# A change to a kernel

A Trainium2 kernel in Tile. Each change is traced through the code before it is run; then its result is given, and at the end why.

## The reference

~~~python
import numpy as np
import jax
import jax.numpy as jnp
def _softmax(x, axis=-1):
    return jax.nn.softmax(x, axis=axis)
def _gelu(x):
    return jax.nn.gelu(x, approximate=True)
def _silu(x):
    return jax.nn.silu(x)
def _sigmoid(x):
    return jax.nn.sigmoid(x)
def _layernorm(x, axis=-1, eps=1e-5):
    m = jnp.mean(x, axis=axis, keepdims=True)
    v = jnp.var(x, axis=axis, keepdims=True)
    return (x - m) / jnp.sqrt(v + eps)
def _scatter_add(tgt, idx, src, axis=0):
    return tgt.at[idx].add(src)
def _segment_sum(src, seg, n):
    return jax.ops.segment_sum(src, seg, n)
kernel_name = 'mk_adj_preln_d2_adj_512_089c84'
def setup_inputs(seed: int = 0):
    np.random.seed(seed)
    _w = jnp.asarray
    def _rec_inputs():
        import jax
        import jax.numpy as jnp
        _gk = jax.random.key(seed)
        x = -0.0005207 + 1.001 * jax.random.normal(jax.random.fold_in(_gk, 1), (4096, 512), jnp.float32)
        _w = (1.0 + jnp.arange(4096, dtype=jnp.float32)) ** -0.5
        _w = _w / _w.mean()
        _pij = jnp.clip(0.00195312 * _w[:, None] * _w[None, :], 0.0, 1.0)
        _a = jax.random.uniform(jax.random.fold_in(_gk, 2), (4096, 4096)) < _pij
        _a = jnp.logical_or(_a, jnp.swapaxes(_a, -1, -2))
        _a = jnp.logical_or(_a, jnp.eye(4096, dtype=bool))
        _af = _a.astype(jnp.float32)
        _af = _af * jax.random.uniform(jax.random.fold_in(_gk, 3), (4096, 4096), jnp.float32, 0.05, 5.41998)
        adj = _af
        return x, adj
    x, adj = _rec_inputs()
    def _L0_gnn_setup():
        import jax, jax.numpy as jnp
        import numpy as np
        N = 4096
        DIM_IN = 512
        DIM_Q = 512
        DIM_K = 512
        N_GRAPHS = 32
        key = jax.random.key(seed)
        ks = jax.random.split(key, 9)
        x = jax.random.normal(ks[0], (N, DIM_IN), dtype=jnp.float32)
        b = jax.random.normal(ks[1], (N, N), dtype=jnp.float32)
        edge_encoding = jax.random.normal(ks[2], (N, N), dtype=jnp.float32)
        ptr = jnp.arange(N_GRAPHS + 1, dtype=jnp.int64) * (N // N_GRAPHS)
        s_in = 1.0 / np.sqrt(DIM_IN)
        Wq = jax.random.normal(ks[3], (DIM_Q, DIM_IN), dtype=jnp.float32) * s_in
        bq = jnp.zeros((DIM_Q,), dtype=jnp.float32)
        Wk = jax.random.normal(ks[4], (DIM_K, DIM_IN), dtype=jnp.float32) * s_in
        bk = jnp.zeros((DIM_K,), dtype=jnp.float32)
        Wv = jax.random.normal(ks[5], (DIM_K, DIM_IN), dtype=jnp.float32) * s_in
        bv = jnp.zeros((DIM_K,), dtype=jnp.float32)
        return {'x': x, 'b': b, 'edge_encoding': edge_encoding, 'ptr': ptr, 'Wq': Wq, 'bq': bq, 'Wk': Wk, 'bk': bk, 'Wv': Wv, 'bv': bv}
    _L0_gnn_all = _L0_gnn_setup()
    _L0_gnn_in = {k: v for k, v in _L0_gnn_all.items() if k in ('ptr', 'Wq', 'bq', 'Wk', 'bk', 'Wv', 'bv', )}
    del _L0_gnn_all
    def _L1_gnn_setup():
        import jax, jax.numpy as jnp
        import numpy as np
        N = 4096
        IN = 512
        H = 8
        D = 64
        EDGE_PROB = 0.01
        key = jax.random.key(seed)
        kx, ka, kw, ko, kd = jax.random.split(key, 5)
        x = jax.random.normal(kx, (N, IN), dtype=jnp.float32)
        adj = (jax.random.uniform(ka, (N, N)) < EDGE_PROB).astype(jnp.float32)
        adj = jnp.maximum(adj, jnp.eye(N, dtype=jnp.float32))
        W = jax.random.normal(kw, (H, IN, D), dtype=jnp.float32) * (1.0 / np.sqrt(IN))
        a_origin = jax.random.normal(ko, (H, D), dtype=jnp.float32) * 0.1
        a_dst = jax.random.normal(kd, (H, D), dtype=jnp.float32) * 0.1
        return {'x': x, 'adj': adj, 'W': W, 'a_origin': a_origin, 'a_dst': a_dst}
    _L1_gnn_all = _L1_gnn_setup()
    _L1_gnn_in = {k: v for k, v in _L1_gnn_all.items() if k in ('W', 'a_origin', 'a_dst', )}
    del _L1_gnn_all
    return {
        "x": x,
        "adj": adj,
        "L0_gnn_ptr": _L0_gnn_in["ptr"],
        "L0_gnn_Wq": _L0_gnn_in["Wq"],
        "L0_gnn_bq": _L0_gnn_in["bq"],
        "L0_gnn_Wk": _L0_gnn_in["Wk"],
        "L0_gnn_bk": _L0_gnn_in["bk"],
        "L0_gnn_Wv": _L0_gnn_in["Wv"],
        "L0_gnn_bv": _L0_gnn_in["bv"],
        "L1_gnn_W": _L1_gnn_in["W"],
        "L1_gnn_a_origin": _L1_gnn_in["a_origin"],
        "L1_gnn_a_dst": _L1_gnn_in["a_dst"],
    }
def reference(x, adj, L0_gnn_ptr, L0_gnn_Wq, L0_gnn_bq, L0_gnn_Wk, L0_gnn_bk, L0_gnn_Wv, L0_gnn_bv, L1_gnn_W, L1_gnn_a_origin, L1_gnn_a_dst):
    import jax
    import jax.numpy as jnp
    def _L0_gnn_ref(x, b, edge_encoding, ptr, Wq, bq, Wk, bk, Wv, bv):
        import jax, jax.numpy as jnp
        import numpy as np
        N = 4096
        DIM_IN = 512
        DIM_Q = 512
        DIM_K = 512
        N_GRAPHS = 32
        n = x.shape[0]
        graph_id = jnp.searchsorted(ptr, jnp.arange(n), side='right') - 1
        mask = graph_id[:, None] == graph_id[None, :]
        query = x @ Wq.T + bq
        key = x @ Wk.T + bk
        value = x @ Wv.T + bv
        scale = 1.0 / jnp.sqrt(jnp.float32(query.shape[-1]))
        a = jnp.where(mask, query @ key.T * scale, 0.0)
        scores = (a + b + edge_encoding) * jnp.where(mask, 1.0, -1000000.0)
        softmax = jax.nn.softmax(scores, axis=-1) * mask
        return softmax @ value
    def _L1_gnn_ref(x, adj, W, a_origin, a_dst):
        import jax, jax.numpy as jnp
        import numpy as np
        N = 4096
        IN = 512
        H = 8
        D = 64
        EDGE_PROB = 0.01
        mx = jnp.einsum('nf,hfd->hnd', x, W)
        s_i = jnp.einsum('hnd,hd->hn', mx, a_origin)
        t_j = jnp.einsum('hnd,hd->hn', mx, a_dst)
        logits = s_i[:, :, None] + t_j[:, None, :]
        neg_inf = jnp.finfo(logits.dtype).min
        masked = jnp.where(adj[None] > 0, logits, neg_inf)
        attn = jax.nn.softmax(masked, axis=-1)
        out_h = jnp.einsum('hij,hjd->hid', attn, mx)
        return jnp.transpose(out_h, (1, 0, 2)).reshape(N, H * D)
    h = jnp.maximum(_layernorm(x, axis=-1), 0.0)
    x = x + _L0_gnn_ref(h, adj, adj, L0_gnn_ptr, L0_gnn_Wq, L0_gnn_bq, L0_gnn_Wk, L0_gnn_bk, L0_gnn_Wv, L0_gnn_bv)
    h = jnp.maximum(_layernorm(x, axis=-1), 0.0)
    x = x + _L1_gnn_ref(h, adj, L1_gnn_W, L1_gnn_a_origin, L1_gnn_a_dst)
    return x
~~~

## The kernel

This version passes the check below. Parts that the changes do not touch are left out, as marked.

~~~python
from contextlib import ExitStack
import concourse.bass as bass
import concourse.tile as tile
from concourse import mybir
from concourse.bass import ds, ts
from concourse.masks import make_identity
from concourse._compat import with_exitstack
F32 = mybir.dt.float32
F32R = mybir.dt.float32r
BF16 = mybir.dt.bfloat16
FP8 = mybir.dt.float8e4
I32 = mybir.dt.int32
AF = mybir.ActivationFunctionType
ALU = mybir.AluOpType
AX = mybir.AxisListType
PSUM = bass.MemoryType.PSUM
DRAM = bass.MemoryType.DRAM
P = 128
N = 4096
D = 512
NT = N // P
KC = D // P
H = 8
HD = D // H
NH = N // 2
G = 2
BY = 4
B = 32
NW = NT // BY
HW = D // 2
WX = D + H
ES = D
EC = ES + H
CB = 3
CW1 = 174
EW = CB * CW1
NEG = -1.0e6
EPS = 1e-5
SCALE = float(D) ** -0.5
BIG_T = 40.0
AB = 7
MIXED = NT // 2
AHEAD = 8
LO = 8
E_MIN, E_MAX = 4.3e-18, 2.3e17
S_MIN, S_MAX = 1e-15, 1e30
ACCEPT = 1.5e-18
# ... lines 48 to 63 left out
):
    nc = tc.nc
    NPTR = ptr.shape[1]
    const = ctx.enter_context(tc.tile_pool(name="const", bufs=1))
    dram = ctx.enter_context(tc.tile_pool(name="dram", bufs=1, space=DRAM))
    small = ctx.enter_context(tc.tile_pool(name="small", bufs=4))
    a_d = dram.tile([NT, P, N // BY], F32, name="a_d")
    hT_d = dram.tile([NW, P, P // B, KC * P], F32, name="hT_d")
    x1_d = dram.tile([NT, P, D], F32, name="x1_d")
    ident = const.tile([P, P], F32, name="ident")
    make_identity(nc, ident)
    one = const.tile([P, 1], F32, name="one")
    nc.gpsimd.memset(one, 1.0)
    neghalf = const.tile([P, 1], F32, name="neghalf")
    nc.gpsimd.memset(neghalf, -0.5)
    bq_sb = const.tile([P, KC], F32, name="bq_sb")
    nc.scalar.dma_start(bq_sb, bq)
    bk_sb = const.tile([P, KC], F32, name="bk_sb")
    nc.scalar.dma_start(bk_sb, bk)
    bv_sb = const.tile([P, D], F32, name="bv_sb")
    rs_all = const.tile([P, NT], F32, name="rs_all")
    e_all = const.tile([P, NT, H], F32, name="e_all")
    den_all = const.tile([P, NT], F32, name="den_all")
    held = const.tile([P, 7], F32, name="held")
    bad_i = const.tile([1, 1], I32, name="bad_i")
    def load_adj(pool, k):
        a = pool.tile([P, NH], F32, name="a")
        nc.sync.dma_start(a, adj[ts(k // 2, P), ts(k % 2, NH)])
        return a
    def moments(src):
        stats = small.tile([P, 6], F32, name="stats")
        nc.vector.bn_stats(stats, src)
        mv = small.tile([P, 2], F32, name="mv")
        nc.vector.bn_aggr(mv, stats)
        ve = small.tile([P, 1], F32, name="ve")
        nc.gpsimd.tensor_scalar(ve, mv[:, 1:2], EPS, None, ALU.add)
        rstd = small.tile([P, 1], F32, name="rstd")
        nc.gpsimd.tensor_tensor(rstd, ve, neghalf, ALU.pow)
        return mv[:, 0:1], rstd
    def norm(src, hn, of=None):
        mean, rstd = of or moments(src)
        nc.vector.tensor_scalar(hn, src, mean, rstd, ALU.subtract, ALU.mult)
    def relu_T(ps_pool, hn, dst):
        pt = ps_pool.tile([P, KC, P], F32, name="pt")
        for k in range(KC):
            nc.tensor.transpose(pt[:, k, :], hn[:, ts(k, P)], ident)
        nc.scalar.activation(dst, pt, AF.Relu)
    def mask_bytes(a8, a, h):
        half = ts(h, NW // 2)
        a8v = a8.rearrange("p (u c q b) -> p u c b q", c=NW, q=B, b=BY)[:, :, half]
        order = ("p (c b u q) -> p u c b q", "p (c u b q) -> p u c b q")[h]
        av = a.rearrange(order, c=NW // 2, b=BY, q=B)
        for u in range(P // B):
            nc.vector.tensor_scalar(
                a8v[:, u], av[:, u], 0.0, None, ALU.is_gt, saturate=False
            )
    def load_weight(pool, src, name, pieces=1, **kw):
        t = pool.tile([P, KC, D], F32, name=name, **kw)
        n = KC // pieces
        for k in range(0, KC, n):
            nc.sync.dma_start(
                t[:, k : k + n], src[k * P : (k + n) * P].rearrange("(k p) m -> p k m", p=P)
            )
        return t
    def load_w1(pool, tmp):
        w = pool.tile([P, KC, WX], F32, name="w1x")
        nc.sync.dma_start(w[:, :, :D], w1.rearrange("(k p) m -> p k m", p=P))
        a_sb = tmp.tile([P, D], F32, name="a_sb", bufs=1)
        nc.sync.dma_start(a_sb, a_dst.to_broadcast([P, D]))
        for k in range(KC):
            wa = tmp.tile([P, D], F32, name="wa", bufs=1)
            nc.vector.tensor_tensor(wa, w[:, k, :D], a_sb, ALU.mult)
            nc.vector.tensor_reduce(
                w[:, k, D:], wa.rearrange("p (h d) -> p h d", d=HD), AX.X, ALU.add
            )
        return w
    def fold(sb, tmp, work, ps_t, ps_p):
        wkT_sb = load_weight(tmp, wkT, "wkT_sb", KC, tag="lo")
        wqT_sb = load_weight(tmp, wqT, "wqT_sb", KC, tag="lo")
        def spread_bias(b):
            pp = ps_p.tile([P, D], F32, name="pp")
            for k in range(KC):
                nc.tensor.matmul(
                    pp[:, ts(k, P)], b[:, k : k + 1].to_broadcast([P, P]), ident,
                    start=True, stop=True,
                )
            row = work.tile([P, D], F32, name="b_row", tag="hn")
            nc.scalar.copy(row, pp)
            return row
        nat = []
        for n, wT in enumerate((wkT_sb, wqT_sb)):
            w = tmp.tile([P, KC, D], F32, name=f"w{n}", tag="lo")
            for k in range(KC):
                pt = ps_t.tile([P, KC, P], F32, name="pt")
                for m in range(KC):
                    nc.tensor.transpose(pt[:, m, :], wT[:, k, ts(m, P)], ident)
                nc.scalar.copy(w[:, :, ts(k, P)], pt)
                if n == 0 and k == 0:
                    rows = [spread_bias(b) for b in (bk_sb, bq_sb)]
            nat.append(w)
        wk, wq = nat
        m_sb = sb.tile([P, KC, D], F32, name="m_sb")
        c_sb = sb.tile([P, KC], F32, name="c_sb")
        u_col = sb.tile([P, KC], F32, name="u_col")
        u_sb = sb.tile([P, D], F32, name="u_sb")
        z_sb = sb.tile([P, 1], F32, name="z_sb")
        for dst, wT, row in ((u_col, wqT_sb, rows[0]), (c_sb, wkT_sb, rows[1])):
            for k in range(KC):
                wb = work.tile([P, D], BF16, name="wb", tag="hu", bufs=1)
                nc.vector.scalar_tensor_tensor(
                    wb, wT[:, k, :], SCALE, row, ALU.mult, ALU.mult, accum_out=dst[:, k : k + 1]
                )
        zk = sb.tile([P, KC], F32, name="zk")
        zp = sb.tile([P, 1], F32, name="zp")
# ... lines 178 to 180 left out
        for m in range(KC):
            if m == 2:
                pp = ps_p.tile([P, D], F32, name="pp")
                for k in range(KC):
                    nc.tensor.matmul(
                        pp[:, ts(k, P)], u_col[:, k : k + 1].to_broadcast([P, P]), ident,
                        start=True, stop=True,
                    )
                nc.scalar.copy(u_sb, pp)
                pp = ps_p.tile([P, D], F32, name="pp")
                nc.tensor.matmul(pp[:, :1], zp.to_broadcast([P, P]), one, start=True, stop=True)
                nc.scalar.copy(z_sb, pp[:, :1])
            pp = ps_p.tile([P, D], F32, name="pp")
            for k in range(KC):
                nc.tensor.matmul(
                    pp, wq[:, k, ts(m, P)], wk[:, k, :], start=(k == 0), stop=(k == KC - 1)
                )
            nc.scalar.mul(m_sb[:, m, :], pp, SCALE)
        return m_sb, c_sb, u_sb, z_sb
    def split(e, dst):
        e3 = e.rearrange("p (c w) -> p c w", c=CB)
        nc.scalar.copy(dst[:, :, 0, :], e3)
        nc.gpsimd.tensor_sub(dst[:, :, 1, :], e3, dst[:, :, 0, :].bitcast(F32))
    def load_row(pool, i):
        row = pool.tile([P, D], F32, name="row1")
        nc.sync.dma_start(row, x1_d[ds(i, 1)].rearrange("o p d -> (o p) d"))
        return row
    def project1(ps_m, hT, w1x):
        pm = [ps_m.tile([P, D], F32, name="pp") for _ in range(2)]
        for g, n in ((1, HW + H), (0, HW)):
            for k in range(KC):
                nc.tensor.matmul(
                    pm[g][:, :n], hT[:, k, :], w1x[:, k, g * HW : g * HW + n],
                    start=(k == 0), stop=(k == KC - 1),
                )
        return pm
    def weigh(e, pm):
        for g in (1, 0):
            nc.vector.tensor_tensor(
                e[:, ts(g, HW)].rearrange("p (h d) -> p h d", d=HD),
                pm[g][:, :HW].rearrange("p (h d) -> p h d", d=HD),
                e[:, ES + g * H // 2 : ES + (g + 1) * H // 2, None].to_broadcast([P, H // 2, HD]),
                ALU.mult,
            )
    def load_mask(sb, i):
        mw = sb.tile([P, P // B, N // BY // (P // B)], F32, name="mw", bufs=1)
        for q in (0, 1, 2, 3):
            nc.sync.dma_start(
                mw[ts(q, B)],
                a_d[ds(i, 1), :, ts(q, mw.shape[2])].rearrange("o (u p) w -> (o p) u w", p=B),
            )
        at8 = sb.tile([P, NW, P, BY], FP8, name="at8", bufs=1)
# ... lines 233 to 238 left out
        at = sb.tile([P, NT, P], F32R, name="at")
        nc.vector.tensor_copy(
            at.rearrange("p (c b) q -> p c b q", b=BY), at8.rearrange("p c q b -> p c b q")
        )
        return at
    def product(pg, at, part, j, c):
        nc.tensor.matmul(
            pg[:, : 2 * CW1], at[:, j, :], part(j)[:, c].rearrange("p s w -> p (s w)"),
            start=(j == 0), stop=(j == NT - 1),
        )
    def aggregate(sb, ps_g, i, part):
        at = load_mask(sb, i)
        pg = ps_g.tile([P, CB, 512], F32, name="pg")
        for j in range(NT):
            for c in range(CB):
                product(pg[:, c], at, part, j, c)
        tot = sb.tile([P, EW], F32, name="tot")
        tot3 = tot.rearrange("p (c w) -> p c w", c=CB)
        nc.scalar.copy(tot3, pg[:, :, :CW1])
        nc.vector.tensor_tensor(tot3, tot3, pg[:, :, CW1 : 2 * CW1], ALU.add)
        return tot
    def scaled(num, r):
        v = num.rearrange("p (h d) -> p h d", d=HD)
        nc.vector.tensor_tensor(v, v, r[:, :, None].to_broadcast([P, r.shape[1], HD]), ALU.mult)
    def graphs_are_tiles(sb):
        ptr_i = sb.tile([1, NPTR], I32, name="ptr_i", tag="row3", bufs=1)
        nc.sync.dma_start(ptr_i, ptr)
        ptr_f = sb.tile([1, NPTR], F32, name="ptr_f", bufs=1)
        nc.vector.tensor_copy(ptr_f, ptr_i)
        ends_i = sb.tile([1, NT, 2], I32, name="ends_i", bufs=1)
        nc.gpsimd.iota(ends_i, pattern=[[P, NT], [P - 1, 2]], base=0, channel_multiplier=0)
        ends = sb.tile([1, NT, 2], F32, name="ends", bufs=1)
        nc.vector.tensor_copy(ends, ends_i)
        ge = sb.tile([1, NT, 2], F32, name="ge", bufs=1)
        for t0 in range(0, NT, 4):
            cmp = sb.tile([1, 8, NPTR], F32, name="cmp", bufs=1)
            nc.vector.tensor_tensor(
                cmp,
                ends[:, t0 : t0 + 4].rearrange("p t e -> p (t e)")[:, :, None].to_broadcast(
                    [1, 8, NPTR]
                ),
                ptr_f[:, None, :].to_broadcast([1, 8, NPTR]),
                ALU.is_ge,
            )
# ... lines 283 to 285 left out
        same = sb.tile([1, NT], F32, name="same", bufs=1)
        nc.vector.tensor_tensor(same, ge[:, :, 0], ge[:, :, 1], ALU.is_equal)
        later = sb.tile([1, NT - 1], F32, name="later", bufs=1)
        nc.vector.tensor_tensor(later, ge[:, 1:, 0], ge[:, : NT - 1, 1], ALU.is_gt)
        good = sb.tile([1, 2], F32, name="good", bufs=1)
        nc.vector.tensor_reduce(good[:, 0:1], same, AX.X, ALU.min)
        nc.vector.tensor_reduce(good[:, 1:2], later, AX.X, ALU.min)
        nc.vector.tensor_tensor(held[0:1, 6:7], good[:, 0:1], good[:, 1:2], ALU.mult)
    w1x = None
    parts = []
    with ExitStack() as straight:
        lo = straight.enter_context(tc.tile_pool(name="lo", bufs=LO // 2))
        with ExitStack() as prep:
            pool1 = prep.enter_context(tc.tile_pool(name="l1", bufs=1, side="right"))
            sb2 = prep.enter_context(tc.tile_pool(name="sb2", bufs=2, side="right"))
            ps_t = prep.enter_context(tc.tile_pool(name="ps_t0", bufs=3, space=PSUM))
            ps_p = prep.enter_context(tc.tile_pool(name="ps_p0", bufs=4, space=PSUM))
            def part_tile(pool, j):
                if j >= LO:
                    return pool.tile([P, CB, 2, CW1], F32R, name=f"part{j}")
                if j % 2 == 0:
                    two.append(pool.tile([P, 2, CB, 2, CW1], F32R, name=f"part{j}", tag="lo"))
                return two[-1][:, j % 2]
            two = []
            def normed1(i):
                row = sb2.tile([P, D], F32, name="row1")
                nc.sync.dma_start(row, x1_d[i])
                norm(row, row)
                hT = sb2.tile([P, KC, P], F32, name="hT1")
                relu_T(ps_t, row, hT)
                return hT
            def weights(i, pm):
                e = sb2.tile([P, EW], F32, name="e")
                nc.gpsimd.memset(e[:, EC:], 1.0)
                nc.scalar.activation(e[:, ES:EC], pm[1][:, HW : HW + H], AF.Exp)
                nc.gpsimd.tensor_copy(e_all[:, i, :], e[:, ES:EC])
                return e
            def finish(e, pm, part):
                weigh(e, pm)
                split(e, part)
                parts.append(part)
            def prepare(i, hT, part):
                pm = project1(ps_p, hT, w1x)
                finish(weights(i, pm), pm, part)
            with (
                tc.tile_pool(name="adj0", bufs=AB, side="right") as ap,
                tc.tile_pool(name="w0", bufs=1, side="right") as wp,
                tc.tile_pool(name="sb0", bufs=2, side="right") as sb,
                tc.tile_pool(name="ps_s0", bufs=1, space=PSUM) as ps_s,
            ):
                def normed(g):
                    hT = sb.tile([P, KC, G * P], F32, name="hT")
                    r = sb.tile([P, G], F32, name="r", bufs=3)
                    hns = []
                    for t in range(G):
                        hn = sb.tile([P, D], F32, name="hn")
                        norm(xg[g][:, t, :], hn)
                        relu_T(ps_t, hn, hT[:, :, ts(t, P)])
                        hns.append(hn)
                    for t, hn in enumerate(hns):
                        hu = sb.tile([P, D], BF16, name="hu", bufs=1)
                        nc.vector.scalar_tensor_tensor(
                            hu, hn, 0.0, u_sb, ALU.max, ALU.mult, accum_out=r[:, t : t + 1]
                        )
                    nc.gpsimd.tensor_scalar(r, r, z_sb, None, ALU.add)
                    return hT, r
                def queries(hT):
                    gT = sb.tile([P, KC, G * P], F32, name="gT")
                    for m in range(KC):
                        pp = ps_p.tile([P, D], F32, name="pp")
                        for k in range(KC):
                            nc.tensor.matmul(
                                pp[:, : G * P], m_sb[:, k, ts(m, P)], hT[:, k, :],
                                start=(k == 0), stop=(k == KC - 1),
                            )
                        nc.scalar.activation(
                            gT[:, m, :], pp[:, : G * P], AF.Identity, bias=c_sb[:, m : m + 1]
                        )
                    return gT
                def values(hT, t):
                    pp = ps_p.tile([P, D], F32, name="pp")
                    for k in range(KC):
                        nc.tensor.matmul(
                            pp, hT[:, k, ts(t, P)], wv[:, k, :], start=(k == 0), stop=(k == KC - 1)
                        )
                    v = sb.tile([P, D], F32, name="v", bufs=4)
                    nc.vector.tensor_add(v, pp, bv_sb)
                    return v
                def read(i, diag, sums):
                    a8 = sb.tile([P, N], FP8, name="a8", bufs=3)
                    n = 1
                    for h in range(2):
# ... lines 378 to 381 left out
                        if 0 <= own < NH:
                            nc.gpsimd.tensor_copy(diag, a[:, ds(own, P)])
                            pieces = ((0, own), (own + P, NH))
                        for c0, c1 in pieces:
                            if c0 < c1:
                                junk = sb.tile([P, NH], BF16, name="junk", bufs=1)
# ... lines 388 to 394 left out
                        if 2 * i + h + AB < 2 * NT:
                            aa[2 * i + h + AB] = load_adj(ap, 2 * i + h + AB)
                    return n
                def seen():
                    return (
                        sb.tile([P, G, P], F32, name="diag", bufs=3),
                        [small.tile([P, 4], F32, name="sums", bufs=8) for _ in range(G)],
                        [],
                    )
                def scores(g, hT, gT, r, diag, sums, counts):
                    pss = ps_s.tile([P, G, P], F32, name="pss")
                    for t in range(G):
                        for k in range(KC):
                            nc.tensor.matmul(
                                pss[:, t, :], gT[:, k, ts(t, P)], hT[:, k, ts(t, P)],
                                start=(k == 0), stop=(k == KC - 1),
                            )
                    s = sb.tile([P, G, P], F32, name="s")
                    nc.vector.scalar_tensor_tensor(s, diag, 2.0, pss, ALU.mult, ALU.add)
                    for t in range(G):
# ... lines 415 to 420 left out
                        nc.vector.reciprocal(rsum, rsum)
                    return s
                def turned(s):
                    ps = ps_s.tile([P, G, P], F32, name="pss")
                    for t in range(G):
                        nc.tensor.transpose(ps[:, t, :], s[:, t, :], ident)
                    sT = sb.tile([P, G, P], F32, name="sT")
                    nc.scalar.copy(sT, ps)
                    return sT
                def attend(sT, v, g, t):
                    i = G * g + t
                    po = ps_p.tile([P, D], F32, name="pp")
                    nc.tensor.matmul(po, sT[:, t, :], v, start=True, stop=True)
                    x1 = sb.tile([P, D], F32, name="x1")
                    nc.vector.scalar_tensor_tensor(
                        x1, po, rs_all[:, i : i + 1], xg[g][:, t, :], ALU.mult, ALU.add
                    )
                    nc.scalar.dma_start(x1_d[i], x1)
                def load_pair(g):
                    xg[g] = sb.tile([P, G, D], F32, name="xg", bufs=3)
                    nc.sync.dma_start(
                        xg[g], x[g * G * P : (g + 1) * G * P, :].rearrange("(t p) d -> p t d", p=P)
                    )
                NG = NT // G
                xg, aa = {}, {}
                m_sb, c_sb, u_sb, z_sb = fold(wp, lo, sb, ps_t, ps_p)
                load_pair(0)
                wv = load_weight(wp, wvT, "wv")
# ... lines 449 to 462 left out
                for g in range(NG):
# ... lines 464 to 469 left out
                    def look_on(t):
                        if not last:
                            i = G * (g + 1) + t
                            nlook[2].append(read(i, nlook[0][:, t, :], nlook[1][t]))
                    def prepare_on(now):
                        if now:
                            i = len(ahead)
                            ahead.append(normed1(i))
                            if i:
                                prepare(i - 1, ahead[i - 1], part_tile(lo, i - 1))
                    s = scores(g, hT, gT, r, *look)
                    prepare_on(last)
                    if not last:
                        ngT = queries(nhT)
                    sT = turned(s)
                    prepare_on(3 <= g and g % 2)
                    nvs = []
                    for t in range(G):
                        look_on(t)
                        attend(sT, vs[t], g, t)
                        prepare_on(last and t == 0)
                        if not last:
                            nvs.append(values(nhT, t))
# ... lines 493 to 496 left out
            hi = straight.enter_context(
                tc.tile_pool(name="hi", bufs=1, reuse_waits="tile")
            )
            sb4 = prep.enter_context(
                tc.tile_pool(name="sb4p", bufs=2, side="right", reuse_waits="tile")
            )
            sb5 = prep.enter_context(
                tc.tile_pool(name="sb5p", bufs=2, side="right", reuse_waits="tile")
            )
            rows, of, blocks, hTs = {}, {}, {}, {}
            def load(i):
                if i < NT:
                    name, bufs = ("rowm", 5) if i >= MIXED else ("rown", 3)
                    rows[i] = sb4.tile([P, D], F32, name=name, bufs=bufs)
                    nc.sync.dma_start(rows[i], x1_d[i])
            def turn(i):
                c, b = divmod(i, BY)
                if b == 0:
                    blocks[c] = sb4.tile([P, P // B, KC, BY, B], F32, name="blocks")
                nc.vector.transpose(
                    blocks[c][:, :, :, b], rows[i].rearrange("p (k q f) -> p q k f", k=KC, f=B)
                )
                if b == BY - 1:
                    nc.sync.dma_start(hT_d[c], blocks[c].rearrange("p q k b r -> p q (k b r)"))
            def move(c):
                hT = sb5.tile([P, P // B, KC, P], F32, name="hT4")
                for q in range(P // B):
                    nc.sync.dma_start(
                        hT[ts(q, B)].rearrange("p u k m -> p u (k m)"),
                        hT_d[c, :, q].rearrange("(u f) w -> f u w", f=B),
                    )
                for u in range(BY):
                    hTs[c * BY + u] = hT[:, u]
            E = mybir.EngineType
            with tc.manual_schedule(engines={E.DVE, E.Activation, E.Pool, E.SP}):
                n = len(ahead) - 1
                hTs[n] = ahead[n]
                before = None
                for i in (1, 2):
                    load(n + i)
                for i in range(MIXED, n + AHEAD + 2):
                    load(i)
                norm(rows[n + 1], rows[n + 1])
                for i in range(n, NT):
                    far, near = i + AHEAD, i + 2
                    near_in = near < MIXED
                    far_in = MIXED <= far < NT
                    if near + 1 < MIXED:
                        load(near + 1)
                    load(far + 2)
                    if MIXED <= far - 1 < NT:
                        turn(far - 1)
                    if (far - 2) % BY == BY - 1 and MIXED <= far - 2 < NT:
                        move((far - 2) // BY)
                    if far_in:
                        of[far] = moments(rows[far])
                    if near_in:
                        of[near] = moments(rows[near])
                    if i + 1 < MIXED:
                        hTs[i + 1] = sb2.tile([P, KC, P], F32, name="hT1")
                        relu_T(ps_t, rows[i + 1], hTs[i + 1])
                    pm = project1(ps_p, hTs[i], w1x)
                    if before:
                        finish(*before)
                    if near_in:
                        norm(rows[near], rows[near], of[near])
                    if far_in:
                        norm(rows[far], rows[far], of[far])
                    before = (weights(i, pm), pm, part_tile(lo if i < LO else hi, i))
                    if far_in:
                        nc.scalar.activation(rows[far], rows[far], AF.Relu)
                finish(*before)
        sb3 = straight.enter_context(
            tc.tile_pool(name="sb3", bufs=2, side="right", reuse_waits="tile")
        )
        ps_g = straight.enter_context(tc.tile_pool(name="ps_g3", bufs=2, space=PSUM))
        nc.gpsimd.memset(held, 1.0)
        def hold(n, src, bound, op):
            ok = sb3.tile([P, NT * H], F32, name="ok", bufs=1)
            ok = ok[:, : src.shape[1]]
            nc.vector.tensor_scalar(ok, src, bound, None, op)
            nc.vector.tensor_reduce(held[:, n : n + 1], ok, AX.X, ALU.min)
        def heads_rest(tot):
            r = small.tile([P, H], F32, name="r")
            nc.vector.tensor_scalar(r, tot[:, ES:EC], 1e-30, None, ALU.max)
            nc.vector.reciprocal(r, r)
            return r
        for i in range(NT - 1):
            row = sb3.tile([P, D], F32, name="row3", bufs=1)
            nc.sync.dma_start(row, x1_d[i])
            tot = aggregate(sb3, ps_g, i, lambda j: parts[j])
            nc.gpsimd.tensor_copy(den_all[:, i : i + 1], tot[:, ES : ES + 1])
            r = heads_rest(tot)
            num = tot[:, :D]
            scaled(num, r)
            nc.gpsimd.tensor_add(num, num, row)
            nc.scalar.dma_start(out[ts(i, P), :], num)
            if i == 1:
                graphs_are_tiles(sb3)
# ... lines 596 to 604 left out
        row = sb3.tile([P, D], F32, name="row3", bufs=1)
        nc.sync.dma_start(row, x1_d[i])
        at = load_mask(sb3, i)
        ps_l = straight.enter_context(tc.tile_pool(name="ps_l3", bufs=2, space=PSUM))
        tot = sb3.tile([P, EW], F32, name="tot")
        rb = sb3.tile([P, EW], F32, name="tot")
        for c in (CB - 1, 0, 1):
            if c == 1:
                pg = ps_g.tile([P, CB, 512], F32, name="pg")[:, 0]
            else:
                pg = ps_l.tile([P, 512], F32, name="pl")
            for j in range(NT):
                product(pg, at, lambda j: parts[j], j, c)
            part = tot[:, ts(c, CW1)]
            nc.scalar.copy(part, pg[:, :CW1])
            nc.vector.tensor_tensor(part, part, pg[:, CW1 : 2 * CW1], ALU.add)
            if c == CB - 1:
                r = heads_rest(tot)
                nc.vector.tensor_scalar(held[:, 5:6], tot[:, ES : ES + 1], 0.0, None, ALU.is_gt)
                all_held = small.tile([P, 1], F32, name="all_held")
                nc.vector.tensor_reduce(all_held, held, AX.X, ALU.min)
                nc.vector.tensor_copy(
                    rb[:, :D].rearrange("p (h d) -> p h d", d=HD),
                    r[:, :, None].to_broadcast([P, H, HD]),
                )
            if c == 0:
                pt = ps_g.tile([P, CB, 512], F32, name="pg")[:, 0, :P]
                nc.tensor.transpose(pt[:1, :], all_held, ident)
                least = small.tile([1, 1], F32, name="least")
                nc.vector.tensor_reduce(least, pt[:1, :], AX.X, ALU.min)
                nc.vector.tensor_scalar(bad_i, least, 1.0, None, ALU.is_lt)
            here = slice(c * CW1, min((c + 1) * CW1, D))
            nc.vector.tensor_tensor(tot[:, here], tot[:, here], rb[:, here], ALU.mult)
            nc.vector.tensor_tensor(tot[:, here], tot[:, here], row[:, here], ALU.add)
            nc.scalar.dma_start(out[ts(i, P), here], tot[:, here])
    bad = nc.values_load(bad_i[0:1, 0:1], min_val=0, max_val=1)
    with tc.If(bad > 0, label="general"):
        qT_d = dram.tile([NT, P, KC, P], F32, name="qT_d")
        kT_d = dram.tile([P, KC, N], F32, name="kT_d")
        v_d = dram.tile([P, NT, D], F32, name="v_d")
        gid_d = dram.tile([NT, P], F32, name="gid_d")
        with (
            tc.tile_pool(name="w0e", bufs=1) as wp,
            tc.tile_pool(name="sb0e", bufs=2) as sb,
            tc.tile_pool(name="ps_t0e", bufs=2, space=PSUM) as ps_t,
            tc.tile_pool(name="ps_p0e", bufs=2, space=PSUM) as ps_p,
        ):
            ptr_i = wp.tile([P, NPTR], I32, name="ptr_i")
            nc.sync.dma_start(ptr_i, ptr.to_broadcast([P, NPTR]))
            ptr_f = wp.tile([P, NPTR], F32, name="ptr_f")
            nc.vector.tensor_copy(ptr_f, ptr_i)
            pos_i = wp.tile([P, NT], I32, name="pos_i")
            nc.gpsimd.iota(pos_i, pattern=[[P, NT]], base=0, channel_multiplier=1)
            pos = wp.tile([P, NT], F32, name="pos")
            nc.vector.tensor_copy(pos, pos_i)
            cmp = wp.tile([P, NT, NPTR], F32, name="cmp")
            nc.vector.tensor_tensor(
                cmp, pos[:, :, None].to_broadcast([P, NT, NPTR]),
                ptr_f[:, None, :].to_broadcast([P, NT, NPTR]), ALU.is_ge,
            )
            gid = wp.tile([P, NT], F32, name="gid")
            nc.vector.tensor_reduce(gid, cmp, AX.X, ALU.add)
            pg = ps_t.tile([P, KC, P], F32, name="pt")
            nc.tensor.transpose(pg[:NT, 0, :], gid, ident)
            gT = sb.tile([NT, P], F32, name="gT")
# ... lines 670 to 674 left out
            with tc.For_i(0, NT, 1) as i:
                row = sb.tile([P, D], F32, name="row")
                nc.sync.dma_start(row, x[ds(i * P, P), :])
                hT = sb.tile([P, KC, P], F32, name="hT")
                norm(row, row)
                relu_T(ps_t, row, hT)
                for dst_d, w, b in ((qT_d, wq, bq_sb), (kT_d, wk, bk_sb)):
                    dst = sb.tile([P, KC, P], F32, name="qk")
                    for m in range(KC):
                        pp = ps_p.tile([P, D], F32, name="pp")
                        for k in range(KC):
                            nc.tensor.matmul(
                                pp[:, :P], w[:, k, ts(m, P)], hT[:, k, :],
                                start=(k == 0), stop=(k == KC - 1),
                            )
# ... lines 690 to 696 left out
                pp = ps_p.tile([P, D], F32, name="pp")
# ... lines 698 to 701 left out
                v = sb.tile([P, D], F32, name="v")
                nc.vector.tensor_add(v, pp, bv_sb)
                nc.sync.dma_start(v_d[:, ds(i, 1), :].rearrange("p o d -> p (o d)"), v)
        CW = 512
        with (
            tc.tile_pool(name="c1", bufs=1) as cp,
            tc.tile_pool(name="sb1", bufs=2) as sb,
            tc.tile_pool(name="ps_t1", bufs=2, space=PSUM) as ps_t,
            tc.tile_pool(name="ps_s1", bufs=2, space=PSUM) as ps_s,
            tc.tile_pool(name="ps_o1", bufs=1, space=PSUM) as ps_o,
        ):
            gid_b = cp.tile([P, N], F32, name="gid_b")
# ... lines 714 to 716 left out
            with tc.For_i(0, NT, 1) as i:
                a = sb.tile([P, N], F32, name="a")
                nc.sync.dma_start(a, adj[ds(i * P, P), :])
                qT = sb.tile([P, KC, P], F32, name="qT1")
                nc.sync.dma_start(qT, qT_d[ds(i, 1)].rearrange("o p k n -> (o p) k n"))
                mine = small.tile([P, 1], F32, name="mine")
                nc.sync.dma_start(mine, gid_d[ds(i, 1)].rearrange("o (p u) -> (o p) u", u=1))
                same = cp.tile([P, N], BF16, name="same1")
                nc.vector.tensor_scalar(same, gid_b, mine, None, ALU.is_equal)
                for c in range(N // CW):
                    kT = sb.tile([P, KC, CW], F32, name="kT1")
                    nc.sync.dma_start(kT, kT_d[:, :, ts(c, CW)])
                    pss = ps_s.tile([P, CW], F32, name="pss1")
# ... lines 730 to 734 left out
                    qk = sb.tile([P, CW], F32, name="qk")
                    nc.vector.scalar_tensor_tensor(qk, pss, SCALE, sm, ALU.mult, ALU.mult)
                    nc.vector.scalar_tensor_tensor(qk, ac, 2.0, qk, ALU.mult, ALU.add)
                    f = sb.tile([P, CW], F32, name="f")
                    nc.vector.tensor_scalar(f, sm, 1.0 - NEG, NEG, ALU.mult, ALU.add)
                    nc.vector.tensor_tensor(ac, qk, f, ALU.mult)
                nmax = small.tile([P, 1], F32, name="nmax")
                nc.vector.tensor_reduce(nmax, a, AX.X, ALU.max, negate=True)
                rsum = small.tile([P, 1], F32, name="rsum")
# ... lines 744 to 746 left out
                po = ps_o.tile([P, D], F32, name="po1")
                for c in range(N // CW):
                    v = sb.tile([P, CW // P, D], F32, name="v1")
                    nc.sync.dma_start(v, v_d[:, ts(c, CW // P), :])
                    pt = ps_t.tile([P, KC, P], F32, name="pt")
                    for u in range(CW // P):
                        nc.tensor.transpose(pt[:, u, :], a[:, ds(c * CW + u * P, P)], ident)
                    sT = sb.tile([P, CW // P, P], F32, name="sT1")
# ... lines 755 to 760 left out
                row = sb.tile([P, D], F32, name="row")
# ... lines 762 to 764 left out
        with (
            tc.tile_pool(name="l1e", bufs=1) as pool1,
            tc.tile_pool(name="ps_t3", bufs=1, space=PSUM) as ps_t,
        ):
            parts_e = pool1.tile([P, NT, CB, 2, CW1], F32R, name="parts_e")
            with tc.tile_pool(name="w1e", bufs=1) as sb:
                w1x = load_w1(pool1, sb)
            t_all = pool1.tile([P, NT, H], F32, name="t_all")
            hsum = pool1.tile([P, NT, KC], F32, name="hsum")
            mx_sum = pool1.tile([P, D], F32, name="mx_sum")
            done = pool1.tile([P, NT, H], F32, name="done")
            nc.vector.memset(done, 0.0)
            shift = pool1.tile([P, H], F32, name="shift")
            levels_i = pool1.tile([1, 1], I32, name="levels_i")
            with tc.tile_pool(name="ps_m3", bufs=2, space=PSUM) as ps_m:
                with tc.tile_pool(name="sb3e", bufs=2) as sb, tc.For_i(0, NT, 1) as i:
                    hT = sb.tile([P, KC, P], F32, name="hT1")
# ... lines 782 to 791 left out
                hs = small.tile([P, KC], F32, name="hs")
                nc.vector.tensor_reduce(hs, hsum.rearrange("p t k -> p k t"), AX.X, ALU.add)
                pm = ps_m.tile([P, D], F32, name="pp")
# ... lines 795 to 800 left out
            mm = small.tile([P, 2, H], F32, name="mm")
# ... lines 802 to 804 left out
            pt = ps_t.tile([P, KC, P], F32, name="pt")
            nc.tensor.transpose(pt[: 2 * H, 0, :], mm.rearrange("p a h -> p (a h)"), ident)
            mcol = small.tile([2 * H, 1], F32, name="mcol")
            nc.vector.tensor_reduce(mcol, pt[: 2 * H, 0, :], AX.X, ALU.max)
            pb = ps_t.tile([P, KC, P], F32, name="pt")
# ... lines 810 to 814 left out
            span = small.tile([P, H], F32, name="span")
            nc.vector.tensor_tensor(span, shift, pb[:, 0, H : 2 * H], ALU.add)
            levels = small.tile([P, 1], F32, name="levels")
# ... lines 818 to 823 left out
            with tc.For_i(0, n_levels, 1):
                with (
                    tc.tile_pool(name="sb4", bufs=2) as sb,
                    tc.tile_pool(name="ps_m4", bufs=2, space=PSUM) as ps_m,
                ):
                    def level_rows(i, row):
                        hT = sb.tile([P, KC, P], F32, name="hT1")
# ... lines 831 to 833 left out
                        te = small.tile([P, H], F32, name="te")
                        nc.vector.tensor_tensor(te, pm[1][:, HW : HW + H], shift, ALU.subtract)
                        nc.vector.tensor_scalar(te, te, 0.0, None, ALU.min)
                        e = sb.tile([P, EW], F32, name="e")
# ... lines 838 to 843 left out
                    with tc.For_i(MIXED, NT, BY) as i:
                        for u in range(BY):
                            row = sb.tile([P, D], F32, name="row1")
# ... lines 847 to 852 left out
                with (
                    tc.tile_pool(name="sb5", bufs=1) as sb,
                    tc.tile_pool(name="ps_g5", bufs=1, space=PSUM) as ps_g,
                    tc.For_i(0, NT, 1) as i,
                ):
                    sofar = sb.tile([P, D], F32, name="sofar")
                    nc.sync.dma_start(sofar, out[ds(i * P, P), :])
                    tot = aggregate(sb, ps_g, i, lambda j: parts_e[:, j])
                    alone = small.tile([P, 1], F32, name="alone")
                    nc.vector.tensor_scalar(alone, tot[:, EC : EC + 1], 0.0, None, ALU.is_equal)
                    n_alone = small.tile([P, 1], F32, name="n_alone")
                    nc.vector.tensor_scalar(n_alone, alone, float(N), None, ALU.mult)
                    den = small.tile([P, H], F32, name="den")
# ... lines 866 to 869 left out
                    take = small.tile([P, H], F32, name="take")
# ... lines 871 to 873 left out
                    r = small.tile([P, H], F32, name="r")
# ... lines 875 to 883 left out
):
# ... lines 885 to 902 left out
    for name, v in ins.items():
        v = np.ascontiguousarray(v)
        arrays[name] = v
        args.append(
            nc.dram_tensor(name, v.shape, mybir.dt.from_np(v.dtype), kind="ExternalInput").ap()
        )
    args.append(nc.dram_tensor("out", (N, D), F32, kind="ExternalOutput").ap())
# ... lines 910 to 914 left out
~~~

## The check

Each version is built for the chip and then run in the instruction-level simulator with its race detector on. The run must end, and the outputs must be finite and agree with the reference within bounds. A version can fail by a data race, a semaphore race, a deadlock, NaN or inf, wrong values, a read of memory that it has not written, or a refusal by the build. The simulator fills memory that was never written with NaN and refuses most reads of bytes that still belong to an earlier tile. Tile gives a tile its slot at its first write; tiles of one tag take their slots in the order in which the code first writes them, while other ready work may be reordered; a deadlock over slots is found when the kernel is built.

## Change 1, to the kernel above

~~~diff
--- before.py
+++ after.py
@@ -197,10 +197,14 @@
                 )
             nc.scalar.mul(m_sb[:, m, :], pp, SCALE)
         return m_sb, c_sb, u_sb, z_sb
-    def split(e, dst):
+    def split(e, dst, later=False):
         e3 = e.rearrange("p (c w) -> p c w", c=CB)
         nc.scalar.copy(dst[:, :, 0, :], e3)
-        nc.gpsimd.tensor_sub(dst[:, :, 1, :], e3, dst[:, :, 0, :].bitcast(F32))
+        def low():
+            nc.gpsimd.tensor_sub(dst[:, :, 1, :], e3, dst[:, :, 0, :].bitcast(F32))
+        if later:
+            return low
+        low()
     def load_row(pool, i):
         row = pool.tile([P, D], F32, name="row1")
         nc.sync.dma_start(row, x1_d[ds(i, 1)].rearrange("o p d -> (o p) d"))
@@ -214,8 +218,8 @@
                     start=(k == 0), stop=(k == KC - 1),
                 )
         return pm
-    def weigh(e, pm):
-        for g in (1, 0):
+    def weigh(e, pm, halves=(1, 0)):
+        for g in halves:
             nc.vector.tensor_tensor(
                 e[:, ts(g, HW)].rearrange("p (h d) -> p h d", d=HD),
                 pm[g][:, :HW].rearrange("p (h d) -> p h d", d=HD),
@@ -320,10 +324,10 @@
                 nc.scalar.activation(e[:, ES:EC], pm[1][:, HW : HW + H], AF.Exp)
                 nc.gpsimd.tensor_copy(e_all[:, i, :], e[:, ES:EC])
                 return e
-            def finish(e, pm, part):
-                weigh(e, pm)
-                split(e, part)
+            def finish(e, pm, part, halves=(1, 0), later=False):
+                weigh(e, pm, halves)
                 parts.append(part)
+                return split(e, part, later)
             def prepare(i, hT, part):
                 pm = project1(ps_p, hT, w1x)
                 finish(weights(i, pm), pm, part)
@@ -537,35 +541,47 @@
                 for i in range(MIXED, n + AHEAD + 2):
                     load(i)
                 norm(rows[n + 1], rows[n + 1])
-                for i in range(n, NT):
+                low = lambda: None
+                for i in range(n, NT - AHEAD + 2):
                     far, near = i + AHEAD, i + 2
-                    near_in = near < MIXED
-                    far_in = MIXED <= far < NT
                     if near + 1 < MIXED:
                         load(near + 1)
                     load(far + 2)
-                    if MIXED <= far - 1 < NT:
+                    if MIXED < far <= NT:
                         turn(far - 1)
-                    if (far - 2) % BY == BY - 1 and MIXED <= far - 2 < NT:
-                        move((far - 2) // BY)
-                    if far_in:
+                    if far % BY == 1 and MIXED < far:
+                        move(far // BY - 1)
+                    low()
+                    if far < NT:
                         of[far] = moments(rows[far])
-                    if near_in:
+                    if near < MIXED:
                         of[near] = moments(rows[near])
                     if i + 1 < MIXED:
                         hTs[i + 1] = sb2.tile([P, KC, P], F32, name="hT1")
                         relu_T(ps_t, rows[i + 1], hTs[i + 1])
                     pm = project1(ps_p, hTs[i], w1x)
                     if before:
-                        finish(*before)
-                    if near_in:
+                        low = finish(*before, later=True)
+                    if near < MIXED:
                         norm(rows[near], rows[near], of[near])
-                    if far_in:
+                    if far < NT:
                         norm(rows[far], rows[far], of[far])
-                    before = (weights(i, pm), pm, part_tile(lo if i < LO else hi, i))
-                    if far_in:
+                    e = weights(i, pm)
+                    halves = (1, 0)
+                    if i < MIXED:
+                        halves = (0,)
+                        for h in range(H // 2, H):
+                            nc.scalar.mul(
+                                e[:, ts(h, HD)], pm[1][:, ts(h - H // 2, HD)],
+                                e[:, ES + h : ES + h + 1],
+                            )
+                    before = (e, pm, part_tile(lo if i < LO else hi, i), halves)
+                    if far < NT:
                         nc.scalar.activation(rows[far], rows[far], AF.Relu)
+                low()
                 finish(*before)
+            for i in range(NT - AHEAD + 2, NT):
+                prepare(i, hTs[i], part_tile(hi, i))
         sb3 = straight.enter_context(
             tc.tile_pool(name="sb3", bufs=2, side="right", reuse_waits="tile")
         )
~~~

### Trace

1. The hunks in order.
 - `split` gains `later`: it may return `low`, the `nc.gpsimd.tensor_sub` that fills `dst[:, :, 1, :]`, instead of issuing it.
 - `weigh` gains `halves`, a choice between the PSUM tiles `pm[1]` and `pm[0]`.
 - `finish` passes both through, appends `part` before `split`, and returns what `split` returns.
 - The manual loop now ends at `NT - AHEAD + 2`. Its guards for `turn`, `move`, `moments` and `norm` are rewritten, which touches `hT_d`, `blocks`, tag `hT4` of `sb5`, and `rows`. `low()` is issued one trip late on tag `e` of `sb2`.
 - For `i < MIXED`, four `nc.scalar.mul` calls replace the `g = 1` half of `weigh`, reading `pm[1]` and writing `e`.
 - The last tiles go through `prepare` after the manual block.

2. The start value `n = len(ahead) - 1`. `NG = NT // G` = 16. `prepare_on(3 <= g and g % 2)` fires at g = 3, 5, 7, 9, 11, 13, 15, which is seven times. `prepare_on(last)` and `prepare_on(last and t == 0)` fire once each, taking `last` as g = 15, since its definition is left out. That gives nine entries, so n = 8, and parts 0 to 7 are prepared, which matches `LO = 8`. Lines 493 to 496 are left out, so the count needs a cross-check. In the earlier loop the first `far` is n + 8, and `of[far] = moments(rows[far])` with its `norm` must reach row 16, so n cannot exceed 8. `range(MIXED, n + AHEAD + 2)` with n = 8 loads rows 16 and 17, and the first trip's `load(far + 2)` loads 18, leaving no gap. So n = 8 and `far` starts at 16.

3. Loop bounds. `range(n, NT - AHEAD + 2)` is 8 to 25, so `far` runs from 16 to 33. Is a `turn` lost or added? The old test `MIXED <= far - 1 < NT` holds for far 17 to 32. The new `MIXED < far <= NT` holds for far 17 to 32. The same tiles 16 to 31 are turned.

4. Is the set of moves unchanged? The old lines ask for `(far - 2) % BY == BY - 1` and `MIXED <= far - 2 < NT`. Then far - 2 is 19, 23, 27 or 31, so far is 21, 25, 29 or 33, with blocks 4, 5, 6 and 7. The new line is `if far % BY == 1 and MIXED < far:`. The values with `far % 4 == 1` in the range are 17, 21, 25, 29 and 33, and 16 < 17 is true. At far = 17 (i = 9) the call is `move(far // BY - 1)` = `move(17 // 4 - 1)` = `move(3)`. The old guard excluded this, as far - 2 = 15 is below `MIXED`. So there is a fifth move.

5. What does `move(3)` read? Its four `nc.sync.dma_start` calls read `hT_d[c, :, q]` with c = 3. The printed writer of `hT_d` is in `turn`: `nc.sync.dma_start(hT_d[c], blocks[c]...)` under `b == BY - 1`. `turn` runs for 16 to 31, so c is 4 to 7, and `hT_d[3]` is not written by it at any time. In program order the first write is `turn(19)` at far = 20, i = 12, three trips after the read. At i = 9 only `turn(16)` has run, with b = 0, which writes `blocks[4]` and issues no DMA. The read therefore meets a DRAM tile with no earlier printed write.

6. Could another printed line have filled `hT_d[3]`? The allocation is `hT_d = dram.tile([NW, P, P // B, KC * P], ...)`, with no memset. The other scratch uses ahead of the `tc.If` name `a_d` and `x1_d`. No writer other than the one in `turn` is printed; the left-out lines of `read` lie in the adjacency pass, which serves `a_d` as `load_mask` reads it. The suspicion stands.

7. Are the moved bytes used as values? `move(3)` sets `hTs[12]` to `hTs[15]`. Then `hTs[i + 1] = sb2.tile(...)` under `i + 1 < MIXED` runs for i = 8 to 14 and replaces `hTs[12]` at i = 11 through `hTs[15]` at i = 14, each before `project1(ps_p, hTs[i], w1x)` takes it. So no matmul sees the garbage and the output values would be unaffected. The DMA still performs the read, and the check fails on such a read of unwritten memory itself.

8. Slots of `hT4`, two buffers. Moves 3, 4, 5, 6, 7 come at i = 9, 13, 17, 21, 25. Move 6 reuses the slot of move 4, whose tiles 16 to 19 are last read at i = 19. Move 7 reuses that of move 5, whose tiles 20 to 23 end at i = 23. No slot cycle arises from the extra move.

9. The delayed `low`. Trip 8 has `before` None, so `low` stays the empty lambda. Trip 9 calls it, then `finish` of 8 returns a real one, which trip 10 issues before `weights(10)` asks for an `e`. With two `e` slots, tile 8's last read is thus issued before tile 10's first write. After trip 25, `low()` closes tile 24 and `finish(*before)` issues tile 25's both halves. Every part gets its low half once.

10. The scalar muls. `pm[1][:, ts(h - H // 2, HD)]` for h = 4 to 7 covers columns 0 to 255, and `e[:, ts(h, HD)]` covers 256 to 511. The factor `e[:, ES + h : ES + h + 1]` was written by the `Exp` in `weights`. The Trainium skill says ScalarE reads PSUM and takes a `[128,1]` operand as its scale. With `halves = (0,)`, VectorE fills columns 0 to 255 from `pm[0]`, a separate full bank. Together they cover what `weigh` covered.

11. The tail. `prepare` for 26 to 31 needs `hTs[26]` to `hTs[31]`. `move(6)` at far = 29 gives 24 to 27, and `move(7)` at far = 33, i = 25, gives 28 to 31. `parts` is appended in index order, 25 by `finish` and then 26 onward. This closes.

12. Weighing. The one fault found is the extra `move(3)` at i = 9, reading `hT_d[3]`, which no printed line writes, on every schedule. Its data is discarded, so wrong values are not the first symptom. The forecast is a read of never-written memory. Less likely is a pass, if a DMA copy of unwritten DRAM into an unread tile goes unnoticed, or a refusal at build for a read of a tile before its first write.

Verdict before the run: it reads memory that it has not written, or goes out of bounds (chance of passing: 6 in 100).

### Result

The version produced NaN or inf.

~~~text
NonfiniteError: hT_d_64 has 65536 nan elements, 100%
~~~

## Trying a fix

Step 4 found this fault, and step 5 its read: the extra `move(3)` at far = 17. The message's `hT_d_64` is `hT_d`; one DMA's `hT_d[c, :, q]` holds 128 * 512 = 65536 elements, all NaN. The `move` guard must start above `MIXED + 1`.

~~~diff
--- before.py
+++ after.py
@@ -550,5 +550,5 @@
                     if MIXED < far <= NT:
                         turn(far - 1)
-                    if far % BY == 1 and MIXED < far:
+                    if far % BY == 1 and MIXED + 1 < far:
                         move(far // BY - 1)
                     low()
~~~

The guard now holds at far = 21, 25, 29 and 33 only, so blocks 4 to 7 are moved, each after its `turn` has stored it. The `turn` guard already matches the old one. No tile or count is added, and `hT4` returns to four moves. What the NaN may have hidden is an ordering fault in the delayed `low`, the ScalarE products or the tail of `prepare` calls. The trace and a recount find none, so a pass is likely. Chance of passing: 88 in 100.

The patched version passed the check.

The pass confirms that excluding far = 17 removes the reported read; the patched version was not run on a chip. The patch cures the fault: block 3 is no longer moved, and the calls for blocks 4 to 7 stay on the trips the old guard gave them. It adds no ordering and gives up nothing of the change. The printed `turn` guard needs no such mend. The delayed `low`, the ScalarE products and the tail passed together; no run tested one of them alone.

## Why change 1 failed

The rule comes from the check: never-written memory holds NaN, and a DMA's read of it fails the version even where the result is later thrown away. The old guard `MIXED <= far - 2 < NT` protected these lines, since 15 < 16 kept far = 17 out. By the code a chip would copy stale bytes into a tile that no matmul reads (not run).

The trace in hindsight. The predicted cause was right; the check reported the read as NaN, where the forecast named unwritten memory. Steps 4 and 5 decided it, by working out far = 17 and the range of c that `turn` writes, and both hold. Step 2 leaned on the left-out definition of `last` and on the left-out lines 493 to 496, but cross-checked n = 8 against the row loads. Step 6 assumed that the left-out lines of `read` write no `hT_d`; the 100% NaN in the message bears that out for the block read. The doubt in step 12, that the copy might go unnoticed, is settled too. That the delayed `low()`, the scalar multiplies and the tail hold together in this simulation is shown by the patched version.

To carry over. When a guard with a range test is rewritten as a modulus and a single bound, evaluate it at the first and the last trips for which the modulus holds, and check that what each index names has been written before it is read, even where the result is later thrown away.
